# A change to a kernel

A Trainium2 kernel in raw Bass. Each change is traced through the code before it is run; then its result is given, and at the end why.

## The inputs

From the reference program:

~~~python
kernel_name = 'mk_dlrm_tower_d1_rec_r8_60d7e8'
~~~

The reference program's inputs, by name, type and shape:

~~~text
r_dense_features: float32 [512, 128]
ids: int32 [512, 26]
tbl_0: float32 [1000, 128]
tbl_1: float32 [125000, 128]
tbl_2: float32 [1250, 128]
tbl_3: float32 [12500, 128]
tbl_4: float32 [1000, 128]
tbl_5: float32 [1250, 128]
tbl_6: float32 [1250, 128]
tbl_7: float32 [12500, 128]
tbl_8: float32 [1000, 128]
tbl_9: float32 [1000, 128]
tbl_10: float32 [1000, 128]
tbl_11: float32 [1000, 128]
tbl_12: float32 [1250, 128]
tbl_13: float32 [1000, 128]
tbl_14: float32 [1000, 128]
tbl_15: float32 [12500, 128]
tbl_16: float32 [12500, 128]
tbl_17: float32 [1250, 128]
tbl_18: float32 [1000, 128]
tbl_19: float32 [1250, 128]
tbl_20: float32 [1250, 128]
tbl_21: float32 [12500, 128]
tbl_22: float32 [1250, 128]
tbl_23: float32 [12500, 128]
tbl_24: float32 [1000, 128]
tbl_25: float32 [1250, 128]
W_top1: float32 [607, 512]
b_top1: float32 [512]
W_top2: float32 [512, 256]
b_top2: float32 [256]
W_top3: float32 [256, 1]
~~~

## The kernel

This version passes the check below.

~~~python
from contextlib import ExitStack
import numpy as np
import concourse.bass as bass
from concourse import mybir
P = 128
BATCH = 512
D = 128
TABLES = 26
ROWS = [1000, 125000, 1250, 12500, 1000, 1250, 1250, 12500, 1000, 1000, 1000, 1000, 1250,
        1000, 1000, 12500, 12500, 1250, 1000, 1250, 1250, 12500, 1250, 12500, 1000, 1250]
FEATURES = TABLES + 1
HIDDEN1, HIDDEN2 = 512, 256
UNIT_BLOCKS1, UNIT_BLOCKS2 = HIDDEN1 // P, HIDDEN2 // P
SHORT = min(ROWS)
ONE_HOT = [f for f in range(TABLES) if ROWS[f] == SHORT][:9]
GATHERED = [f for f in range(TABLES) if f not in ONE_HOT]
ROW_PARTS = 125
CHUNKS = SHORT // ROW_PARTS
NQ, NG = len(ONE_HOT), len(GATHERED)
TILE = P
TILES = BATCH // TILE
SLOTS = FEATURES
FEATURE_OF_SLOT = [0] + [f + 1 for f in ONE_HOT] + [f + 1 for f in GATHERED]
SAMPLES_AT_ONCE = 4
QUADRANT = P // SAMPLES_AT_ONCE
GROUPS = TILE // SAMPLES_AT_ONCE
HALF_GROUPS = GROUPS // 2
JLOW = 3
JQ = SLOTS // JLOW
TURNED = JLOW * GROUPS
KEPT = [JLOW * (jq + 1) - 1 for jq in range(JQ)]
PAIR_AT = [sum(KEPT[:jq]) for jq in range(JQ)]
PAIR_ROWS = sum(KEPT)
BLOCKS_PER_BANK = 4
TURN_LOTS = [range(b, min(b + BLOCKS_PER_BANK, JQ)) for b in range(0, JQ, BLOCKS_PER_BANK)]
GATHERS_PER_BANK = 4
GATHER_LOTS = [list(range(k, min(k + GATHERS_PER_BANK, NG))) for k in range(0, NG, GATHERS_PER_BANK)]
LOTS = len(GATHER_LOTS)
RAW_RING, SPLIT_RING, ONE_HOT_RING, IDS_RING = 3, 2, 2, 3
C_IDENT, C_BASE, C_B1, C_B2, C_W3 = 0, P, P + 1, P + 5, P + 7
C_END = C_W3 + 2
def pair_rows():
    rows = np.full((PAIR_ROWS, JLOW), -1)
    for jq in range(JQ):
        for jj in range(JLOW):
            j = JLOW * jq + jj
            for i in range(j):
                a, b = sorted((FEATURE_OF_SLOT[i], FEATURE_OF_SLOT[j]))
                rows[PAIR_AT[jq] + i, jj] = D + a * (FEATURES - 1) - a * (a - 1) // 2 + b - a - 1
    return rows
def stages():
    order = []
    early = [("gather", t, lot) for t in range(2) for lot in range(LOTS)]
    for q in range(NQ):
        order.append(("one_hot", q))
        if q >= 1 and early:
            order.append(early.pop(0))
    order += early
    for t in range(TILES):
        fills = [("gather", t + 1, lot) for lot in range(LOTS)] if 1 <= t < TILES - 1 else []
        before = [("layer1", t - 1, 0), ("layer1", t - 1, 1), ("layer2", t - 1), ("layer3", t - 1)] if t else []
        order += [("gram", t, 0)] + before[0:1] + [("gram", t, 1)] + before[1:2] + fills[0:1]
        order += [("first_turn", t)] + before[2:3] + fills[1:2] + [("second_turn", t)] + before[3:4] + fills[2:]
    t = TILES - 1
    return order + [("layer1", t, 0), ("layer1", t, 1), ("layer2", t), ("layer3", t)]
STAGES = stages()
FILLS = [s for s in STAGES if s[0] in ("one_hot", "gather")]
ONE_HOT_DONE = STAGES.index(("one_hot", NQ - 1))
def fills_with(q):
    return FILLS.index(("one_hot", q)) + 1
def copier(k):
    late = STAGES.index(FILLS[k]) > ONE_HOT_DONE
    return "dve" if late and k % 2 else "act"
def copies_until(engine, last):
    return sum(copier(k) == engine for k in range(last + 1))
def last_fill_of(tile):
    return max(k for k, f in enumerate(FILLS) if f[0] == "one_hot" or f[1] == tile)
def dlrm_tower(nc, ids_gather, ids_one_hot, dense_t, tables, w_pairs, w_dense, w2, small, out):
    f32, f32r, i32 = mybir.dt.float32, mybir.dt.float32r, mybir.dt.int32
    ALU = mybir.AluOpType
    ACT = mybir.ActivationFunctionType
    with ExitStack() as ctx:
        def sb(name, shape, dtype=f32):
            return ctx.enter_context(nc.sbuf_tensor(name, shape, dtype))
        def bank(name):
            return ctx.enter_context(nc.psum_tensor(name, [P, 512], f32))
        def sem(name):
            return ctx.enter_context(nc.semaphore(name))
        gather_ids = sb("gather_ids", [P, TILES * NG], i32)
        gathered = sb("gathered", [P, TILES, NG, D])
        spread_ids = sb("spread_ids", [P, IDS_RING, BATCH], i32)
        shifted_ids = sb("shifted_ids", [P, SPLIT_RING, BATCH])
        table_raw = sb("table_raw", [P, RAW_RING, CHUNKS, D])
        table_hi = sb("table_hi", [P, SPLIT_RING, CHUNKS, D], f32r)
        table_lo = sb("table_lo", [P, SPLIT_RING, CHUNKS, D], f32r)
        one_hot = sb("one_hot", [P, ONE_HOT_RING, CHUNKS, BATCH], f32r)
        dense = sb("dense", [P, BATCH])
        columns = sb("columns", [P, BATCH, SLOTS])
        gram = sb("gram", [P, SLOTS, GROUPS])
        half_turned = sb("half_turned", [TURNED, SAMPLES_AT_ONCE, PAIR_ROWS])
        pairs = sb("pairs", [PAIR_ROWS, JLOW, TILE])
        w_pairs_sb = sb("w_pairs_sb", [PAIR_ROWS, JLOW, HIDDEN1])
        w_dense_parts = sb("w_dense_parts", [P, 2, HIDDEN1])
        w_dense_sum = sb("w_dense_sum", [P, HIDDEN1])
        w2_sb = sb("w2_sb", [P, UNIT_BLOCKS1, HIDDEN2])
        hidden1 = sb("hidden1", [P, UNIT_BLOCKS1, TILE])
        hidden2 = sb("hidden2", [P, UNIT_BLOCKS2, TILE])
        consts = sb("consts", [P, C_END])
        warm = sb("warm", [P, 1])
        y = sb("y", [P, TILES])
        ident = consts[:, C_IDENT:C_IDENT + P]
        fill_bank = [bank("fill_bank0"), bank("fill_bank1")]
        gram_bank = [bank("gram_bank0"), bank("gram_bank1")]
        turn_bank = [bank("turn_bank0"), bank("turn_bank1"), gram_bank[0]]
        pairs_bank = bank("pairs_bank")
        layer_bank = bank("layer_bank")
        gather_ids_in = sem("gather_ids_in")
        consts_in = sem("consts_in")
        dense_in = sem("dense_in")
        spread_ids_in = [sem(f"spread_ids_in{r}") for r in range(IDS_RING)]
        table_in = [sem(f"table_in{r}") for r in range(RAW_RING)]
        rows_in = [[sem(f"rows_in{t}_{lot}") for lot in range(LOTS)] for t in range(TILES)]
        w_pairs_in = sem("w_pairs_in")
        w_dense_in = sem("w_dense_in")
        w2_in = sem("w2_in")
        warm_ready = sem("warm_ready")
        shifted_ready = sem("shifted_ready")
        hi_ready = sem("hi_ready")
        lo_ready = sem("lo_ready")
        one_hot_ready = sem("one_hot_ready")
        fill_done = sem("fill_done")
        copied = {"act": sem("copied_by_act"), "dve": sem("copied_by_dve")}
        dense_slot_ready = sem("dense_slot_ready")
        gram_pads_ready = sem("gram_pads_ready")
        gram_done = sem("gram_done")
        gram_copied = [sem("gram_copied0"), sem("gram_copied1")]
        turn_done = [sem(f"turn_done{b}") for b in range(len(TURN_LOTS))]
        turn_copied = [sem(f"turn_copied{b}") for b in range(len(TURN_LOTS))]
        pairs_done = sem("pairs_done")
        pairs_copied = sem("pairs_copied")
        w_dense_ready = sem("w_dense_ready")
        layer1_done = sem("layer1_done")
        hidden1_ready = sem("hidden1_ready")
        layer2_done = sem("layer2_done")
        hidden2_ready = sem("hidden2_ready")
        layer3_done = sem("layer3_done")
        y_ready = sem("y_ready")
        out_written = sem("out_written")
        block = ctx.enter_context(nc.Block())
        @block.sync
        def _(sp):
            def load_table(q):
                table = tables[ONE_HOT[q]].rearrange("(p c) d -> p (c d)", c=CHUNKS)
                even = ROW_PARTS // 16 * 16
                dst = table_raw[:, q % RAW_RING].rearrange("p c d -> p (c d)")
                if q >= RAW_RING:
                    sp.wait_ge(lo_ready, q - RAW_RING + 1)
                sp.dma_start(dst[0:even, :], table[0:even, :]).then_inc(table_in[q % RAW_RING], 16)
                sp.dma_start(dst[even:ROW_PARTS, :],
                             table[even:ROW_PARTS, :]).then_inc(table_in[q % RAW_RING], 16)
            def load_spread_ids(q):
                if q >= IDS_RING:
                    sp.wait_ge(shifted_ready, q - IDS_RING + 1)
                sp.dma_start(spread_ids[:, q % IDS_RING, :], ids_one_hot[q:q + 1, :].partition_broadcast(P)
                             ).then_inc(spread_ids_in[q % IDS_RING], 16)
            sp.dma_start(gather_ids[:], ids_gather).then_inc(gather_ids_in, 16)
            load_table(0)
            load_table(1)
            for q in range(2, NQ):
                load_spread_ids(q)
                load_table(q)
                if q == 3:
                    sp.dma_start(w_dense_parts[:], w_dense).then_inc(w_dense_in, 16)
                if q == 4:
                    sp.dma_start(w_pairs_sb[:], w_pairs).then_inc(w_pairs_in, 16)
                    sp.dma_start(w2_sb[:], w2).then_inc(w2_in, 16)
            sp.wait_ge(y_ready, TILES)
            sp.dma_start(out, y[:]).then_inc(out_written, 16)
            sp.wait_ge(out_written, 16)
        @block.gpsimd
        def _(pool):
            pool.wait_ge(gather_ids_in, 16)
            for t in range(TILES):
                for lot, members in enumerate(GATHER_LOTS):
                    for k in members:
                        at = t * NG + k
                        pool.indirect_dma_start(
                            out=gathered[:, t, k, :], out_offset=None, in_=tables[GATHERED[k]],
                            in_offset=bass.IndirectOffsetOnAxis(ap=gather_ids[:, at:at + 1], axis=0),
                        ).then_inc(rows_in[t][lot], 16)
        def fill_copy(k):
            kind, *of = FILLS[k]
            if kind == "one_hot":
                return columns[:, :, 1 + of[0]], fill_bank[k % 2][:, :]
            t, lot = of
            members = GATHER_LOTS[lot]
            slot = 1 + NQ + members[0]
            src = fill_bank[k % 2][:, 0:len(members) * TILE].rearrange("p (f n) -> p n f", n=TILE)
            return columns[:, t * TILE:(t + 1) * TILE, slot:slot + len(members)], src
        def gram_copy(half):
            src = gram_bank[half][:, 0:HALF_GROUPS * SLOTS].rearrange("p (g j) -> p j g", j=SLOTS)
            return gram[:, :, half * HALF_GROUPS:(half + 1) * HALF_GROUPS], src
        def turn_copy(b, jq):
            at = (jq - TURN_LOTS[b][0]) * P
            src = turn_bank[b][0:TURNED, at:at + P].rearrange("p (s i) -> p s i", i=QUADRANT)
            return half_turned[:, :, PAIR_AT[jq]:PAIR_AT[jq] + KEPT[jq]], src[:, :, 0:KEPT[jq]]
        @block.scalar
        def _(act):
            copy = nc.scalar.copy
            for q in range(2):
                act.dma_start(spread_ids[:, q, :], ids_one_hot[q:q + 1, :].partition_broadcast(P)
                              ).then_inc(spread_ids_in[q], 16)
                if q == 0:
                    act.dma_start(consts[:], small).then_inc(consts_in, 16)
            act.dma_start(dense[:], dense_t).then_inc(dense_in, 16)
            act.wait_ge(warm_ready, 1)
            nc.scalar.activation(warm[:], warm[:], ACT.Identity)
            def shift(q):
                act.wait_ge(spread_ids_in[q % IDS_RING], 16 * (q // IDS_RING + 1))
                if q >= SPLIT_RING:
                    act.wait_ge(one_hot_ready, CHUNKS * (q - SPLIT_RING + 1))
                nc.scalar.activation(shifted_ids[0:ROW_PARTS, q % SPLIT_RING],
                                     spread_ids[0:ROW_PARTS, q % IDS_RING], ACT.Identity,
                                     bias=consts[0:ROW_PARTS, C_BASE:C_BASE + 1]).then_inc(shifted_ready, 1)
            def split_hi(q):
                act.wait_ge(table_in[q % RAW_RING], 32 * (q // RAW_RING + 1))
                if q >= SPLIT_RING:
                    act.wait_ge(fill_done, fills_with(q - SPLIT_RING))
                copy(table_hi[0:ROW_PARTS, q % SPLIT_RING],
                     table_raw[0:ROW_PARTS, q % RAW_RING]).then_inc(hi_ready, 1)
            act.wait_ge(consts_in, 16)
            for q in range(2):
                shift(q)
                split_hi(q)
            act.wait_ge(dense_in, 16)
            copy(columns[:, :, 0], dense[:]).then_inc(dense_slot_ready, 1)
            for stage, *of in STAGES:
                if stage in ("one_hot", "gather"):
                    k = FILLS.index((stage, *of))
                    ahead = of[0] + 2 if stage == "one_hot" and of[0] + 2 < NQ else None
                    if ahead is not None:
                        shift(ahead)
                    if copier(k) == "act":
                        act.wait_ge(fill_done, k + 1)
                        copy(*fill_copy(k)).then_inc(copied["act"], 1)
                    if ahead is not None:
                        split_hi(ahead)
                elif stage == "gram" and of[1] == 0:
                    act.wait_ge(gram_done, 2 * of[0] + 1)
                    copy(*gram_copy(0)).then_inc(gram_copied[0], 1)
                elif stage == "first_turn":
                    for b in (0, 2):
                        act.wait_ge(turn_done[b], of[0] + 1)
                        for jq in TURN_LOTS[b]:
                            last = copy(*turn_copy(b, jq))
                        last.then_inc(turn_copied[b], 1)
                elif stage == "layer1" and of[1] == 1:
                    act.wait_ge(layer1_done, of[0] + 1)
                    for m in range(UNIT_BLOCKS1):
                        last = nc.scalar.activation(
                            hidden1[:, m, :], layer_bank[:, m * TILE:(m + 1) * TILE], ACT.Relu,
                            bias=consts[:, C_B1 + m:C_B1 + m + 1])
                    last.then_inc(hidden1_ready, 1)
                elif stage == "layer2":
                    act.wait_ge(layer2_done, of[0] + 1)
                    for m in range(UNIT_BLOCKS2):
                        last = nc.scalar.activation(
                            hidden2[:, m, :], layer_bank[:, m * TILE:(m + 1) * TILE], ACT.Relu,
                            bias=consts[:, C_B2 + m:C_B2 + m + 1])
                    last.then_inc(hidden2_ready, 1)
                elif stage == "layer3":
                    act.wait_ge(layer3_done, of[0] + 1)
                    copy(y[:, of[0]:of[0] + 1], layer_bank[:, 0:1]).then_inc(y_ready, 1)
        @block.vector
        def _(dve):
            copy = nc.vector.tensor_copy
            nc.vector.memset(warm[:], 0.0).then_inc(warm_ready, 1)
            for half in range(2):
                nc.vector.memset(gram_bank[half][:], 0.0).then_inc(gram_pads_ready, 1)
            for q in range(NQ):
                dve.wait_ge(shifted_ready, q + 1)
                if q >= ONE_HOT_RING:
                    dve.wait_ge(fill_done, fills_with(q - ONE_HOT_RING))
                for c in range(CHUNKS):
                    nc.vector.tensor_scalar(
                        one_hot[0:ROW_PARTS, q % ONE_HOT_RING, c, :], shifted_ids[0:ROW_PARTS, q % SPLIT_RING],
                        float(c), None, ALU.is_equal).then_inc(one_hot_ready, 1)
                dve.wait_ge(hi_ready, q + 1)
                nc.vector.tensor_tensor(
                    table_lo[0:ROW_PARTS, q % SPLIT_RING], table_raw[0:ROW_PARTS, q % RAW_RING],
                    table_hi[0:ROW_PARTS, q % SPLIT_RING].bitcast(f32), ALU.subtract).then_inc(lo_ready, 1)
            dve.wait_ge(w_dense_in, 16)
            nc.vector.tensor_tensor(w_dense_sum[:], w_dense_parts[:, 0, :], w_dense_parts[:, 1, :],
                                    ALU.add).then_inc(w_dense_ready, 1)
            for stage, *of in STAGES:
                if stage in ("one_hot", "gather"):
                    k = FILLS.index((stage, *of))
                    if copier(k) == "dve":
                        dve.wait_ge(fill_done, k + 1)
                        copy(*fill_copy(k)).then_inc(copied["dve"], 1)
                elif stage == "gram" and of[1] == 1:
                    dve.wait_ge(gram_done, 2 * of[0] + 2)
                    copy(*gram_copy(1)).then_inc(gram_copied[1], 1)
                elif stage == "first_turn":
                    dve.wait_ge(turn_done[1], of[0] + 1)
                    for jq in TURN_LOTS[1]:
                        last = copy(*turn_copy(1, jq))
                    last.then_inc(turn_copied[1], 1)
                elif stage == "second_turn":
                    dve.wait_ge(pairs_done, of[0] + 1)
                    copy(pairs[:].rearrange("c j (s g) -> c s j g", g=GROUPS),
                         pairs_bank[0:PAIR_ROWS, 0:SAMPLES_AT_ONCE * TURNED].rearrange(
                             "c (s j g) -> c s j g", s=SAMPLES_AT_ONCE, g=GROUPS)).then_inc(pairs_copied, 1)
        @block.tensor
        def _(pe):
            def bank_free(k):
                if k >= 2:
                    pe.wait_ge(copied[copier(k - 2)], copies_until(copier(k - 2), k - 2))
            def multiply_table(k, q):
                bank_free(k)
                pe.wait_ge(hi_ready, q + 1)
                for c in range(CHUNKS):
                    pe.wait_ge(one_hot_ready, q * CHUNKS + c + 1)
                    nc.tensor.matmul(fill_bank[k % 2][:], table_hi[0:ROW_PARTS, q % SPLIT_RING, c, :],
                                     one_hot[0:ROW_PARTS, q % ONE_HOT_RING, c, :],
                                     start=(c == 0), stop=False)
                pe.wait_ge(lo_ready, q + 1)
                for c in range(CHUNKS):
                    last = nc.tensor.matmul(fill_bank[k % 2][:], table_lo[0:ROW_PARTS, q % SPLIT_RING, c, :],
                                            one_hot[0:ROW_PARTS, q % ONE_HOT_RING, c, :],
                                            start=False, stop=(c == CHUNKS - 1))
                last.then_inc(fill_done, 1)
            def turn_rows(k, t, lot):
                bank_free(k)
                members = GATHER_LOTS[lot]
                if t == 0 and lot == 0:
                    pe.wait_ge(consts_in, 16)
                pe.wait_ge(rows_in[t][lot], 16 * len(members))
                for n, f in enumerate(members):
                    last = nc.tensor.transpose(fill_bank[k % 2][:, n * TILE:(n + 1) * TILE],
                                               gathered[:, t, f, :], ident)
                last.then_inc(fill_done, 1)
            def dot_products(t, half):
                if t == 0 and half == 0:
                    pe.wait_ge(dense_slot_ready, 1)
                    pe.wait_ge(gram_pads_ready, 2)
                if half == 0:
                    for who in ("act", "dve"):
                        count = copies_until(who, last_fill_of(t))
                        if count:
                            pe.wait_ge(copied[who], count)
                if t:
                    pe.wait_ge(gram_copied[half], t)
                    if half == 0:
                        pe.wait_ge(turn_copied[2], t)
                for g in range(HALF_GROUPS):
                    for s in range(SAMPLES_AT_ONCE):
                        n = t * TILE + s * GROUPS + half * HALF_GROUPS + g
                        last = nc.tensor.matmul(
                            gram_bank[half][s * QUADRANT:s * QUADRANT + SLOTS, g * SLOTS:(g + 1) * SLOTS],
                            columns[:, n, :], columns[:, n, :], start=True, stop=True)
                last.then_inc(gram_done, 1)
            def first_turn(t):
                for half in range(2):
                    pe.wait_ge(gram_copied[half], t + 1)
                for b, lot in enumerate(TURN_LOTS):
                    if t:
                        pe.wait_ge(turn_copied[b], t)
                    for n, jq in enumerate(lot):
                        last = nc.tensor.transpose(
                            turn_bank[b][0:TURNED, n * P:(n + 1) * P],
                            gram[:, JLOW * jq:JLOW * (jq + 1), :].rearrange("p j g -> p (j g)"), ident)
                    last.then_inc(turn_done[b], 1)
            def second_turn(t):
                for b in range(len(TURN_LOTS)):
                    pe.wait_ge(turn_copied[b], t + 1)
                if t:
                    pe.wait_ge(pairs_copied, t)
                for s in range(SAMPLES_AT_ONCE):
                    last = nc.tensor.transpose(pairs_bank[0:PAIR_ROWS, s * TURNED:(s + 1) * TURNED],
                                               half_turned[:, s, :], ident[0:TURNED, 0:TURNED])
                last.then_inc(pairs_done, 1)
            def layer1(t, half):
                if half == 0:
                    if t == 0:
                        pe.wait_ge(w_dense_ready, 1)
                        pe.wait_ge(w_pairs_in, 16)
                    else:
                        pe.wait_ge(y_ready, t)
                    pe.wait_ge(pairs_copied, t + 1)
                for m in range(half * UNIT_BLOCKS1 // 2, (half + 1) * UNIT_BLOCKS1 // 2):
                    units = slice(m * P, (m + 1) * P)
                    sums = layer_bank[:, m * TILE:(m + 1) * TILE]
                    nc.tensor.matmul(sums, w_dense_sum[:, units], dense[:, t * TILE:(t + 1) * TILE],
                                     start=True, stop=False)
                    for jj in range(JLOW):
                        last = nc.tensor.matmul(sums, w_pairs_sb[:, jj, units], pairs[:, jj, :],
                                                start=False, stop=(jj == JLOW - 1))
                if half == 1:
                    last.then_inc(layer1_done, 1)
            def layer2(t):
                if t == 0:
                    pe.wait_ge(w2_in, 16)
                pe.wait_ge(hidden1_ready, t + 1)
                for m in range(UNIT_BLOCKS2):
                    for k in range(UNIT_BLOCKS1):
                        last = nc.tensor.matmul(layer_bank[:, m * TILE:(m + 1) * TILE],
                                                w2_sb[:, k, m * P:(m + 1) * P], hidden1[:, k, :],
                                                start=(k == 0), stop=(k == UNIT_BLOCKS1 - 1))
                last.then_inc(layer2_done, 1)
            def layer3(t):
                pe.wait_ge(hidden2_ready, t + 1)
                for k in range(UNIT_BLOCKS2):
                    last = nc.tensor.matmul(layer_bank[:, 0:1], hidden2[:, k, :],
                                            consts[:, C_W3 + k:C_W3 + k + 1],
                                            start=(k == 0), stop=(k == UNIT_BLOCKS2 - 1))
                last.then_inc(layer3_done, 1)
            for stage, *of in STAGES:
                if stage == "one_hot":
                    multiply_table(FILLS.index((stage, *of)), *of)
                elif stage == "gather":
                    turn_rows(FILLS.index((stage, *of)), *of)
                elif stage == "gram":
                    dot_products(*of)
                elif stage == "first_turn":
                    first_turn(*of)
                elif stage == "second_turn":
                    second_turn(*of)
                elif stage == "layer1":
                    layer1(*of)
                elif stage == "layer2":
                    layer2(*of)
                elif stage == "layer3":
                    layer3(*of)
def kernel(**inputs):
    import concourse.bacc as bacc
    from concourse.bass_utils import run_bass_kernel_spmd
    x = {name: np.ascontiguousarray(a) for name, a in inputs.items()}
    ids = x["ids"]
    w1 = x["W_top1"]
    padded = np.concatenate([w1, np.zeros((1, HIDDEN1), w1.dtype)])
    small = np.zeros((P, C_END), np.float32)
    small[:, C_IDENT:C_IDENT + P] = np.eye(P, dtype=np.float32)
    small[:, C_BASE] = np.arange(P) * -CHUNKS
    small[:, C_B1:C_B2] = x["b_top1"].reshape(-1, P).T
    small[:, C_B2:C_W3] = x["b_top2"].reshape(-1, P).T
    small[:, C_W3:C_END] = x["W_top3"].reshape(-1, P).T
    arrays = {
        "ids_gather": ids[:, GATHERED].reshape(TILES, TILE, NG).transpose(1, 0, 2).reshape(P, TILES * NG),
        "ids_one_hot": ids[:, ONE_HOT].T,
        "dense_t": x["r_dense_features"].T,
        "w_pairs": padded[pair_rows()],
        "w_dense": np.stack([w1[0:D], w1[-D:]], axis=1),
        "w2": x["W_top2"].reshape(UNIT_BLOCKS1, P, HIDDEN2).transpose(1, 0, 2),
        "small": small,
    }
    arrays |= {f"tbl_{f}": x[f"tbl_{f}"] for f in range(TABLES)}
    arrays = {name: np.ascontiguousarray(a) for name, a in arrays.items()}
    nc = bacc.Bacc("TRN2", target_bir_lowering=False, num_devices=1)
    d = {name: nc.dram_tensor(name, a.shape, mybir.dt.from_np(a.dtype), kind="ExternalInput").ap()
         for name, a in arrays.items()}
    out = nc.dram_tensor("out", (P, TILES), mybir.dt.float32, kind="ExternalOutput").ap()
    dlrm_tower(nc, d["ids_gather"], d["ids_one_hot"], d["dense_t"],
               [d[f"tbl_{f}"] for f in range(TABLES)], d["w_pairs"], d["w_dense"], d["w2"], d["small"], out)
    r = run_bass_kernel_spmd(nc, [arrays], core_ids=[0])
    return np.ascontiguousarray(r.results[0]["out"].T).reshape(BATCH, 1)
~~~

## The check

Each version is built for the chip and then run in the instruction-level simulator with its race detector on. The run must end, and the outputs must be finite and agree with the reference within bounds. A version can fail by a data race, a semaphore race, a deadlock, NaN or inf, wrong values, a read of memory that it has not written, or a refusal by the build. The simulator fills memory that was never written with NaN and refuses most reads of bytes that still belong to an earlier tile.

## Change 1, to the kernel above

~~~diff
--- before.py
+++ after.py
@@ -11,6 +11,7 @@
 FEATURES = TABLES + 1
 HIDDEN1, HIDDEN2 = 512, 256
 UNIT_BLOCKS1, UNIT_BLOCKS2 = HIDDEN1 // P, HIDDEN2 // P
+HALF_BLOCKS1 = UNIT_BLOCKS1 // 2
 SHORT = min(ROWS)
 ONE_HOT = [f for f in range(TABLES) if ROWS[f] == SHORT][:9]
 GATHERED = [f for f in range(TABLES) if f not in ONE_HOT]
@@ -50,22 +51,33 @@
     return rows
 def stages():
     order = []
-    early = [("gather", t, lot) for t in range(2) for lot in range(LOTS)]
+    early = [("gather", 0, lot) for lot in range(LOTS)] + [("gather", 1, 0)]
     for q in range(NQ):
         order.append(("one_hot", q))
         if q >= 1 and early:
             order.append(early.pop(0))
     order += early
     for t in range(TILES):
-        fills = [("gather", t + 1, lot) for lot in range(LOTS)] if 1 <= t < TILES - 1 else []
-        before = [("layer1", t - 1, 0), ("layer1", t - 1, 1), ("layer2", t - 1), ("layer3", t - 1)] if t else []
-        order += [("gram", t, 0)] + before[0:1] + [("gram", t, 1)] + before[1:2] + fills[0:1]
-        order += [("first_turn", t)] + before[2:3] + fills[1:2] + [("second_turn", t)] + before[3:4] + fills[2:]
+        fills = [("gather", t + 1, lot) for lot in range(LOTS) if t < TILES - 1 and (t + 1, lot) != (1, 0)]
+        order.append(("gram", t, 0))
+        if t == 0:
+            order += [("gram", t, 1)] + fills[0:2] + [("first_turn", t)] + fills[2:] + [("second_turn", t)]
+            continue
+        if t > 1:
+            order.append(("layer3", t - 2))
+        order += [("layer1", t - 1, 0), ("gram", t, 1), ("layer1", t - 1, 1), ("first_turn", t)]
+        if t < TILES - 1:
+            order += fills[0:2] + [("second_turn", t), fills[2], ("layer2", t - 1, 0)] + fills[3:]
+        else:
+            order += [("layer2", t - 1, 0), ("second_turn", t)]
+        order.append(("layer2", t - 1, 1))
     t = TILES - 1
-    return order + [("layer1", t, 0), ("layer1", t, 1), ("layer2", t), ("layer3", t)]
+    return order + [("layer3", t - 1), ("layer1", t, 0), ("layer1", t, 1), ("layer2", t, 0), ("layer2", t, 1),
+                    ("layer3", t)]
 STAGES = stages()
 FILLS = [s for s in STAGES if s[0] in ("one_hot", "gather")]
 ONE_HOT_DONE = STAGES.index(("one_hot", NQ - 1))
+EARLY_FILLS = sum(s[0] in ("one_hot", "gather") for s in STAGES[:STAGES.index(("gram", 0, 0))])
 def fills_with(q):
     return FILLS.index(("one_hot", q)) + 1
 def copier(k):
@@ -73,6 +85,10 @@
     return "dve" if late and k % 2 else "act"
 def copies_until(engine, last):
     return sum(copier(k) == engine for k in range(last + 1))
+def bank_of(k):
+    return k % 4 if k < EARLY_FILLS else (k - EARLY_FILLS) % 2
+def before_in_bank(k):
+    return max((n for n in range(k) if bank_of(n) == bank_of(k)), default=None)
 def last_fill_of(tile):
     return max(k for k, f in enumerate(FILLS) if f[0] == "one_hot" or f[1] == tile)
 def dlrm_tower(nc, ids_gather, ids_one_hot, dense_t, tables, w_pairs, w_dense, w2, small, out):
@@ -109,11 +125,13 @@
         warm = sb("warm", [P, 1])
         y = sb("y", [P, TILES])
         ident = consts[:, C_IDENT:C_IDENT + P]
-        fill_bank = [bank("fill_bank0"), bank("fill_bank1")]
+        fill_bank = [bank(f"fill_bank{b}") for b in range(4)]
         gram_bank = [bank("gram_bank0"), bank("gram_bank1")]
-        turn_bank = [bank("turn_bank0"), bank("turn_bank1"), gram_bank[0]]
+        turn_bank = [fill_bank[2], fill_bank[3], gram_bank[0]]
         pairs_bank = bank("pairs_bank")
         layer_bank = bank("layer_bank")
+        layer1_bank = [turn_bank[0], layer_bank]
+        layer2_bank = [gram_bank[1], turn_bank[1]]
         gather_ids_in = sem("gather_ids_in")
         consts_in = sem("consts_in")
         dense_in = sem("dense_in")
@@ -140,9 +158,9 @@
         pairs_copied = sem("pairs_copied")
         w_dense_ready = sem("w_dense_ready")
         layer1_done = sem("layer1_done")
-        hidden1_ready = sem("hidden1_ready")
+        hidden1_ready = [sem("hidden1_ready0"), sem("hidden1_ready1")]
         layer2_done = sem("layer2_done")
-        hidden2_ready = sem("hidden2_ready")
+        hidden2_ready = [sem("hidden2_ready0"), sem("hidden2_ready1")]
         layer3_done = sem("layer3_done")
         y_ready = sem("y_ready")
         out_written = sem("out_written")
@@ -164,11 +182,13 @@
                 sp.dma_start(spread_ids[:, q % IDS_RING, :], ids_one_hot[q:q + 1, :].partition_broadcast(P)
                              ).then_inc(spread_ids_in[q % IDS_RING], 16)
             sp.dma_start(gather_ids[:], ids_gather).then_inc(gather_ids_in, 16)
-            load_table(0)
-            load_table(1)
-            for q in range(2, NQ):
+            for q in range(NQ):
                 load_spread_ids(q)
+                if q == 0:
+                    sp.dma_start(consts[:], small).then_inc(consts_in, 16)
                 load_table(q)
+                if q == 1:
+                    sp.dma_start(dense[:], dense_t).then_inc(dense_in, 16)
                 if q == 3:
                     sp.dma_start(w_dense_parts[:], w_dense).then_inc(w_dense_in, 16)
                 if q == 4:
@@ -191,11 +211,11 @@
         def fill_copy(k):
             kind, *of = FILLS[k]
             if kind == "one_hot":
-                return columns[:, :, 1 + of[0]], fill_bank[k % 2][:, :]
+                return columns[:, :, 1 + of[0]], fill_bank[bank_of(k)][:, :]
             t, lot = of
             members = GATHER_LOTS[lot]
             slot = 1 + NQ + members[0]
-            src = fill_bank[k % 2][:, 0:len(members) * TILE].rearrange("p (f n) -> p n f", n=TILE)
+            src = fill_bank[bank_of(k)][:, 0:len(members) * TILE].rearrange("p (f n) -> p n f", n=TILE)
             return columns[:, t * TILE:(t + 1) * TILE, slot:slot + len(members)], src
         def gram_copy(half):
             src = gram_bank[half][:, 0:HALF_GROUPS * SLOTS].rearrange("p (g j) -> p j g", j=SLOTS)
@@ -207,12 +227,6 @@
         @block.scalar
         def _(act):
             copy = nc.scalar.copy
-            for q in range(2):
-                act.dma_start(spread_ids[:, q, :], ids_one_hot[q:q + 1, :].partition_broadcast(P)
-                              ).then_inc(spread_ids_in[q], 16)
-                if q == 0:
-                    act.dma_start(consts[:], small).then_inc(consts_in, 16)
-            act.dma_start(dense[:], dense_t).then_inc(dense_in, 16)
             act.wait_ge(warm_ready, 1)
             nc.scalar.activation(warm[:], warm[:], ACT.Identity)
             def shift(q):
@@ -254,20 +268,17 @@
                         for jq in TURN_LOTS[b]:
                             last = copy(*turn_copy(b, jq))
                         last.then_inc(turn_copied[b], 1)
-                elif stage == "layer1" and of[1] == 1:
-                    act.wait_ge(layer1_done, of[0] + 1)
-                    for m in range(UNIT_BLOCKS1):
+                elif stage == "layer1" and of[1] == 0:
+                    act.wait_ge(layer1_done, 2 * of[0] + 1)
+                    for m in range(HALF_BLOCKS1):
                         last = nc.scalar.activation(
-                            hidden1[:, m, :], layer_bank[:, m * TILE:(m + 1) * TILE], ACT.Relu,
+                            hidden1[:, m, :], layer1_bank[0][:, m * TILE:(m + 1) * TILE], ACT.Relu,
                             bias=consts[:, C_B1 + m:C_B1 + m + 1])
-                    last.then_inc(hidden1_ready, 1)
-                elif stage == "layer2":
-                    act.wait_ge(layer2_done, of[0] + 1)
-                    for m in range(UNIT_BLOCKS2):
-                        last = nc.scalar.activation(
-                            hidden2[:, m, :], layer_bank[:, m * TILE:(m + 1) * TILE], ACT.Relu,
-                            bias=consts[:, C_B2 + m:C_B2 + m + 1])
-                    last.then_inc(hidden2_ready, 1)
+                    last.then_inc(hidden1_ready[0], 1)
+                elif stage == "layer2" and of[1] == 0:
+                    act.wait_ge(layer2_done, 2 * of[0] + 1)
+                    nc.scalar.activation(hidden2[:, 0, :], layer2_bank[0][:, 0:TILE], ACT.Relu,
+                                         bias=consts[:, C_B2:C_B2 + 1]).then_inc(hidden2_ready[0], 1)
                 elif stage == "layer3":
                     act.wait_ge(layer3_done, of[0] + 1)
                     copy(y[:, of[0]:of[0] + 1], layer_bank[:, 0:1]).then_inc(y_ready, 1)
@@ -289,6 +300,7 @@
                 nc.vector.tensor_tensor(
                     table_lo[0:ROW_PARTS, q % SPLIT_RING], table_raw[0:ROW_PARTS, q % RAW_RING],
                     table_hi[0:ROW_PARTS, q % SPLIT_RING].bitcast(f32), ALU.subtract).then_inc(lo_ready, 1)
+            dve.wait_ge(consts_in, 16)
             dve.wait_ge(w_dense_in, 16)
             nc.vector.tensor_tensor(w_dense_sum[:], w_dense_parts[:, 0, :], w_dense_parts[:, 1, :],
                                     ALU.add).then_inc(w_dense_ready, 1)
@@ -306,6 +318,19 @@
                     for jq in TURN_LOTS[1]:
                         last = copy(*turn_copy(1, jq))
                     last.then_inc(turn_copied[1], 1)
+                elif stage == "layer1" and of[1] == 1:
+                    dve.wait_ge(layer1_done, 2 * of[0] + 2)
+                    for m in range(HALF_BLOCKS1):
+                        at = HALF_BLOCKS1 + m
+                        last = nc.vector.tensor_scalar(
+                            hidden1[:, at, :], layer1_bank[1][:, m * TILE:(m + 1) * TILE],
+                            consts[:, C_B1 + at:C_B1 + at + 1], 0.0, ALU.add, ALU.max)
+                    last.then_inc(hidden1_ready[1], 1)
+                elif stage == "layer2" and of[1] == 1:
+                    dve.wait_ge(layer2_done, 2 * of[0] + 2)
+                    nc.vector.tensor_scalar(hidden2[:, 1, :], layer2_bank[1][:, 0:TILE],
+                                            consts[:, C_B2 + 1:C_B2 + 2], 0.0, ALU.add,
+                                            ALU.max).then_inc(hidden2_ready[1], 1)
                 elif stage == "second_turn":
                     dve.wait_ge(pairs_done, of[0] + 1)
                     copy(pairs[:].rearrange("c j (s g) -> c s j g", g=GROUPS),
@@ -314,19 +339,20 @@
         @block.tensor
         def _(pe):
             def bank_free(k):
-                if k >= 2:
-                    pe.wait_ge(copied[copier(k - 2)], copies_until(copier(k - 2), k - 2))
+                n = before_in_bank(k)
+                if n is not None:
+                    pe.wait_ge(copied[copier(n)], copies_until(copier(n), n))
             def multiply_table(k, q):
                 bank_free(k)
                 pe.wait_ge(hi_ready, q + 1)
                 for c in range(CHUNKS):
                     pe.wait_ge(one_hot_ready, q * CHUNKS + c + 1)
-                    nc.tensor.matmul(fill_bank[k % 2][:], table_hi[0:ROW_PARTS, q % SPLIT_RING, c, :],
+                    nc.tensor.matmul(fill_bank[bank_of(k)][:], table_hi[0:ROW_PARTS, q % SPLIT_RING, c, :],
                                      one_hot[0:ROW_PARTS, q % ONE_HOT_RING, c, :],
                                      start=(c == 0), stop=False)
                 pe.wait_ge(lo_ready, q + 1)
                 for c in range(CHUNKS):
-                    last = nc.tensor.matmul(fill_bank[k % 2][:], table_lo[0:ROW_PARTS, q % SPLIT_RING, c, :],
+                    last = nc.tensor.matmul(fill_bank[bank_of(k)][:], table_lo[0:ROW_PARTS, q % SPLIT_RING, c, :],
                                             one_hot[0:ROW_PARTS, q % ONE_HOT_RING, c, :],
                                             start=False, stop=(c == CHUNKS - 1))
                 last.then_inc(fill_done, 1)
@@ -337,7 +363,7 @@
                     pe.wait_ge(consts_in, 16)
                 pe.wait_ge(rows_in[t][lot], 16 * len(members))
                 for n, f in enumerate(members):
-                    last = nc.tensor.transpose(fill_bank[k % 2][:, n * TILE:(n + 1) * TILE],
+                    last = nc.tensor.transpose(fill_bank[bank_of(k)][:, n * TILE:(n + 1) * TILE],
                                                gathered[:, t, f, :], ident)
                 last.then_inc(fill_done, 1)
             def dot_products(t, half):
@@ -353,6 +379,8 @@
                     pe.wait_ge(gram_copied[half], t)
                     if half == 0:
                         pe.wait_ge(turn_copied[2], t)
+                    elif t > 1:
+                        pe.wait_ge(hidden2_ready[0], t - 1)
                 for g in range(HALF_GROUPS):
                     for s in range(SAMPLES_AT_ONCE):
                         n = t * TILE + s * GROUPS + half * HALF_GROUPS + g
@@ -363,9 +391,14 @@
             def first_turn(t):
                 for half in range(2):
                     pe.wait_ge(gram_copied[half], t + 1)
+                if t == 0:
+                    for who in ("act", "dve"):
+                        pe.wait_ge(copied[who], copies_until(who, EARLY_FILLS - 1))
+                else:
+                    pe.wait_ge(hidden1_ready[0], t)
+                    if t > 1:
+                        pe.wait_ge(hidden2_ready[1], t - 1)
                 for b, lot in enumerate(TURN_LOTS):
-                    if t:
-                        pe.wait_ge(turn_copied[b], t)
                     for n, jq in enumerate(lot):
                         last = nc.tensor.transpose(
                             turn_bank[b][0:TURNED, n * P:(n + 1) * P],
@@ -374,8 +407,6 @@
             def second_turn(t):
                 for b in range(len(TURN_LOTS)):
                     pe.wait_ge(turn_copied[b], t + 1)
-                if t:
-                    pe.wait_ge(pairs_copied, t)
                 for s in range(SAMPLES_AT_ONCE):
                     last = nc.tensor.transpose(pairs_bank[0:PAIR_ROWS, s * TURNED:(s + 1) * TURNED],
                                                half_turned[:, s, :], ident[0:TURNED, 0:TURNED])
@@ -385,32 +416,31 @@
                     if t == 0:
                         pe.wait_ge(w_dense_ready, 1)
                         pe.wait_ge(w_pairs_in, 16)
-                    else:
-                        pe.wait_ge(y_ready, t)
                     pe.wait_ge(pairs_copied, t + 1)
-                for m in range(half * UNIT_BLOCKS1 // 2, (half + 1) * UNIT_BLOCKS1 // 2):
-                    units = slice(m * P, (m + 1) * P)
-                    sums = layer_bank[:, m * TILE:(m + 1) * TILE]
+                elif t:
+                    pe.wait_ge(y_ready, t)
+                for m in range(HALF_BLOCKS1):
+                    units = slice((half * HALF_BLOCKS1 + m) * P, (half * HALF_BLOCKS1 + m + 1) * P)
+                    sums = layer1_bank[half][:, m * TILE:(m + 1) * TILE]
                     nc.tensor.matmul(sums, w_dense_sum[:, units], dense[:, t * TILE:(t + 1) * TILE],
                                      start=True, stop=False)
                     for jj in range(JLOW):
                         last = nc.tensor.matmul(sums, w_pairs_sb[:, jj, units], pairs[:, jj, :],
                                                 start=False, stop=(jj == JLOW - 1))
-                if half == 1:
-                    last.then_inc(layer1_done, 1)
-            def layer2(t):
-                if t == 0:
+                last.then_inc(layer1_done, 1)
+            def layer2(t, half):
+                if t == 0 and half == 0:
                     pe.wait_ge(w2_in, 16)
-                pe.wait_ge(hidden1_ready, t + 1)
-                for m in range(UNIT_BLOCKS2):
-                    for k in range(UNIT_BLOCKS1):
-                        last = nc.tensor.matmul(layer_bank[:, m * TILE:(m + 1) * TILE],
-                                                w2_sb[:, k, m * P:(m + 1) * P], hidden1[:, k, :],
-                                                start=(k == 0), stop=(k == UNIT_BLOCKS1 - 1))
+                for k in range(UNIT_BLOCKS1):
+                    if half == 0 and k % HALF_BLOCKS1 == 0:
+                        pe.wait_ge(hidden1_ready[k // HALF_BLOCKS1], t + 1)
+                    last = nc.tensor.matmul(layer2_bank[half][:, 0:TILE],
+                                            w2_sb[:, k, half * P:(half + 1) * P], hidden1[:, k, :],
+                                            start=(k == 0), stop=(k == UNIT_BLOCKS1 - 1))
                 last.then_inc(layer2_done, 1)
             def layer3(t):
-                pe.wait_ge(hidden2_ready, t + 1)
                 for k in range(UNIT_BLOCKS2):
+                    pe.wait_ge(hidden2_ready[k], t + 1)
                     last = nc.tensor.matmul(layer_bank[:, 0:1], hidden2[:, k, :],
                                             consts[:, C_W3 + k:C_W3 + k + 1],
                                             start=(k == 0), stop=(k == UNIT_BLOCKS2 - 1))
~~~

### Trace

1. Hunks in order.
   - `HALF_BLOCKS1` = 2.
   - `stages()`: gather (1,0) stays early; (1,1..4) move into tile 0; layer2 gets halves; layer3 moves one tile later.
   - `EARLY_FILLS`, `bank_of`, `before_in_bank`: fill banks become a ring of four, then of two.
   - Banks: four fill banks; turn, layer1 and layer2 banks become aliases.
   - `hidden1_ready` and `hidden2_ready` become pairs.
   - SP takes over the consts, dense and first spread-id loads; the ACT loads go.
   - `fill_copy` uses `bank_of`.
   - ACT handles half 0 of layer1 and layer2; DVE handles half 1 with `tensor_scalar` and gains a `consts_in` wait.
   - PE: new `bank_free`, new waits in gram and first_turn; the `turn_copied` and `pairs_copied` waits go; layer1, layer2 and layer3 are rewritten.

2. Constants. Ten tables have 1000 rows and nine are taken, so NQ=9, NG=17, LOTS=5, CHUNKS=8, SLOTS=27, JQ=9, and there are three turn lots (4, 4, 1 blocks). PSUM: 4 fill + 2 gram + pairs + layer = 8 banks, which is exactly eight.

3. Stage list by hand. `early` holds six gathers, popped at q=1..6. Fills: k0 oh0, k1 oh1, k2 g00, k3 oh2, k4 g01, k5 oh3, k6 g02, k7 oh4, k8 g03, k9 oh5, k10 g04, k11 oh6, k12 g10, k13 oh7, k14 oh8. EARLY_FILLS=15.
   - t0: gram00, gram01, k15, k16, turn1, k17, k18, turn2.
   - t1: gram10, L1(0,0), gram11, L1(0,1), turn1, k19, k20, turn2, k21, L2(0,0), k22, k23, L2(0,1).
   - t2: gram20, L3(0), L1(1,0), gram21, L1(1,1), turn1, k24, k25, turn2, k26, L2(1,0), k27, k28, L2(1,1).
   - t3: gram30, L3(1), L1(2,0), gram31, L1(2,1), turn1, L2(2,0), turn2, L2(2,1).
   - Tail: L3(2), L1(3,0), L1(3,1), L2(3,0), L2(3,1), L3(3).

   Every gather occurs once: 6+4+5+5=20.

4. Fill ring. k4 uses bank 0 and waits for k0. k14 uses bank 2 and waits for k10. k15 uses bank 0: `before_in_bank` gives 12, an ACT copy, count 13. k16 uses bank 1 and waits for k13, count 14. k17 uses bank 0 and waits for k15, which is late and odd, so DVE count 1. Late fills never touch banks 2 and 3. Closed by `bank_free`.

5. Do the gram matmuls see all columns? `last_fill_of(0)` is 14 and `last_fill_of(1)` is 18 (g14), both before their gram stage. `last_fill_of(2)` is 23 and `last_fill_of(3)` is 28, also before. Counts are per engine, and each copier walks STAGES in order.

6. Bank fill2 (turn 0, layer1 half 0). The first turn at t=0 needs k14's copy: `copies_until(who, EARLY_FILLS - 1)` gives ACT 15, DVE 0. A wait for 0 is met at once. L1(t,0) follows `second_turn(t)`, which waited `turn_copied[0]` ≥ t+1. At t≥1, first_turn(t) overwrites L1(t-1,0) after `hidden1_ready[0]` ≥ t, ACT's increment after its last read. The removed `turn_copied` wait is covered by second_turn(t-1) earlier on PE.

7. Bank fill3 (turn 1, layer2 half 1). L2(t,1) follows second_turn(t+1), which waited `turn_copied[1]` ≥ t+2; for t=2 the list has turn2 of tile 3 before L2(2,1). first_turn(2) overwrites L2(0,1) after `hidden2_ready[1]` ≥ 1; first_turn(3) waits ≥ 2. L2(3,1) overwrites L2(2,1) after L3(2) waited `hidden2_ready[1]` ≥ 3.

8. Bank gram1 (gram half 1, layer2 half 0). L2(0,0) follows first_turn(1), which waited `gram_copied[1]` ≥ 2. gram21 then waits `hidden2_ready[0]` ≥ 1 and gram31 ≥ 2. L2(3,0) follows L3(2)'s wait for 3. Does layer2 output spoil the zeroed pad rows 27..31 of each quadrant? Yes, gram1 pads now hold finite layer2 sums and are copied into `gram`. The transpose puts them at i=27..31 of each 32 columns, and `src[:, :, 0:KEPT[jq]]` keeps at most 26. They are dropped.

9. Bank gram0: turn 2 writes it after `gram_copied[0]`; gram(t,0) waits `turn_copied[2]` ≥ t. Both lines stay.

10. layer_bank (layer1 half 1, layer3). L3(t) needs DVE's reads of L1(t,1) finished: L2(t,0) waited `hidden1_ready[1]` ≥ t+1 earlier on PE. L1(t,1) waits `y_ready` ≥ t; L3(0) comes before L1(1,1), and L3(2) before L1(3,1). No wait points at a later stage.

11. SBUF reuse. ACT writes hidden1 blocks 0 and 1 of tile t+1 after `layer1_done` ≥ 2(t+1)+1. That PE increment follows L2(t,1) in program order, and the Trainium skill's TensorE page says MATMULs start and complete in program order, so the old reads are finished. DVE's blocks 2 and 3 are the same with 2(t+1)+2. hidden2: L3(0) precedes L2(1,0), and L3(2) precedes L2(3,0). pairs: second_turn(t+1) comes after L1(t,1), so its copy is later than the reads. pairs_bank lost its wait, but L1(t-1,0) waited `pairs_copied` ≥ t before second_turn(t). half_turned and gram are ordered likewise through `turn_done` and `gram_done`.

12. Counts. `layer1_done` gets 8 increments; the waits are 1,3,5,7 on ACT and 2,4,6,8 on DVE. `layer2_done` is the same. `y_ready` reaches 4, which SP waits for. Each new ready semaphore has a single incrementing engine.

13. Legality of DVE's new operation. `tensor_scalar` has one PSUM tensor input, a `[P,1]` SBUF pointer scalar and the immediate 0.0, add then max, written as fp32 to SBUF. The VectorE page of the Trainium skill allows a `[P,1]` scalar, and the PSUM page allows one PSUM input. All operands start in partition 0. max(x+b, 0) equals the old Relu. hidden1 index `at` is 2, 3 and matches `units` (half*2+m). L2 half 1 uses w2 columns 128..255 and bias C_B2+1.

14. Loads. SP issues spread 0, consts, table 0, spread 1, table 1, dense, then spread 2 and so on. At q=3 it waits `shifted_ready` ≥ 1 and `lo_ready` ≥ 1; those need only data already issued (consts, spread 0, table 0). No cycle. DVE waits `consts_in` before its biases; ACT keeps its own waits for consts and dense; PE reaches dense through `dense_slot_ready`, which ACT posts after `dense_in`. Increments per load are unchanged.

15. Cross-engine progress: ACT, DVE and PE walk the same STAGES, and each wait names the same or an earlier stage. DVE's prefix needs fills up to oh6 and `w_dense_in`, issued at q=3; early copies are all ACT's. No deadlock appears.

16. Weighing. No fault is left. The riskiest new access is L2(t,0) writing gram1 between gram(t+1,1) and gram(t+2,1); it is closed by first_turn's `pe.wait_ge(gram_copied[half], t + 1)` on one side and `pe.wait_ge(hidden2_ready[0], t - 1)` on the other. A small doubt remains over the zero-valued DVE wait. The forecast is a pass.

Verdict before the run: it passes the check (chance of passing: 92 in 100).

### Result

The version passed the check.

## Why change 1 passed

A near version failed with a data race:

~~~text
PsumBankConflict: PSUM bank conflict (core 0): PE WRITE(layer_bank) and the earlier Activation READ(layer_bank) both use PSUM bank 7, partitions 0-31, and nothing orders them: the earlier instruction is Activation instruction #56 and engine PE is only synchronized with Activation instructions through #54.
Prior Instruction I-428 : ACT TensorCopy wait:S[layer3_done]>=1 out=[dt.float32@y_set:[[4, 128], [1, 1]]] in=[dt.float32@layer_bank_set:[[512, 128], [1, 1]]]  update:S[y_ready]++1
[cut]
~~~

From that version to this one:

~~~diff
--- before.py
+++ after.py
@@ -419,7 +419,5 @@
                     pe.wait_ge(pairs_copied, t + 1)
                 elif t:
-                    pe.wait_ge(hidden1_ready[1], t)
-                    if t > 1:
-                        pe.wait_ge(y_ready, t - 1)
+                    pe.wait_ge(y_ready, t)
                 for m in range(HALF_BLOCKS1):
                     units = slice((half * HALF_BLOCKS1 + m) * P, (half * HALF_BLOCKS1 + m + 1) * P)
~~~

The place that could most easily break is `layer_bank`. After the change it holds layer1 half 1 and, one tile later, the layer3 result. PE writes `layer3(t-1)` there, ACT copies it out with `copy(y[:, of[0]:of[0] + 1], layer_bank[:, 0:1])`, and PE then writes `layer1(t, 1)` into the same bank. The line that orders that write after the copy is `pe.wait_ge(y_ready, t)`.

The near version waited for `hidden1_ready[1]` at t, and for `y_ready` only at t - 1 and only when t > 1. At t=1 it therefore had no `y_ready` wait, although `layer3(0)` had already been issued before `layer1(1, 0)`. The message names that pair: a PE write of `layer_bank` against ACT's read I-428, which waits `layer3_done` >= 1 and increments `y_ready`. The message's rule is that both use PSUM bank 7, partitions 0-31, and nothing orders them.

`hidden1_ready[1]` >= t is still met earlier on PE, by `layer2(t-1, 0)`, so dropping that wait loses nothing. The count cannot stall: before `layer1(t, 1)`, layer3 stages 0 to t-1 have been issued, so `y_ready` reaches t.

On a chip. No chip run of this version is shown, and a pass in the simulator leaves that open.

The trace in hindsight. Step 10 decided it: it pairs the ACT read of `layer_bank` with `y_ready` >= t and checks that the layer3 stages come first.

Step 2 is right at "Ten tables have 1000 rows and nine are taken". ROWS holds 1000 at indices 0, 4, 8, 9, 10, 11, 13, 14, 18 and 24, which is ten, so the count stands. 

Step 16's doubt over the DVE wait for 0 is settled for the simulator by the pass.

To carry over. When a PSUM bank gains a second use and stages are reordered, check that each PE write waits for the count of the latest read issued before it, not a lower count.
